# A change to a kernel

A Trainium2 kernel in raw Bass. Each change is traced through the code before it is run; then its result is given, and at the end why.

## The inputs

From the reference program:

~~~python
kernel_name = 'mk_prb_d1_jaxref_r8_ecc7ff'
_drawn_inputs = setup_inputs
def setup_inputs(seed: int=0):
    np.random.seed(seed)
    _w = jnp.asarray
    def _L0_attn_setup():
        import jax, jax.numpy as jnp
        import numpy as np
        D_MODEL = 256
        N_HEADS = 16
        N_KV = 4
        GROUP = N_HEADS // N_KV
        D_K = D_MODEL // N_HEADS
        D_V = D_MODEL // N_KV
        THETA = 10000.0
        Q_DIM = N_HEADS * D_K
        K_DIM = N_KV * D_K
        V_DIM = N_KV * D_V
        def _apply_rope(t, sin, cos):
            half = t.shape[-1] // 2
            x1, x2 = (t[..., :half], t[..., half:])
            rot = jnp.concatenate([-x2, x1], axis=-1)
            return t * cos + rot * sin
        key = jax.random.key(seed)
        k1, k2, k3 = jax.random.split(key, 3)
        x = jax.random.normal(k1, (2, 256, D_MODEL), dtype=jnp.float32)
        W_attn = jax.random.normal(k2, (D_MODEL, Q_DIM + K_DIM + V_DIM), dtype=jnp.float32) * 0.02
        W_out = jax.random.normal(k3, (N_HEADS * D_V, D_MODEL), dtype=jnp.float32) * 0.02
        b_out = jnp.zeros((D_MODEL,), dtype=jnp.float32)
        return {'x': x, 'W_attn': W_attn, 'W_out': W_out, 'b_out': b_out}
    _L0_attn_in = _L0_attn_setup()
    def _L0_ffn_setup():
        import jax, jax.numpy as jnp
        import numpy as np
        H, I, E, K = (256, 512, 8, 2)
        B, S = (1, 256)
        def _silu_mul(gu):
            d = gu.shape[-1] // 2
            return jax.nn.silu(gu[..., :d]) * gu[..., d:]
        key = jax.random.key(seed)
        ks = jax.random.split(key, 6)
        w_scale = 0.02
        return {'x': jax.random.normal(ks[0], (B, S, H), jnp.float32), 'gate_w': jax.random.normal(ks[1], (H, E), jnp.float32) * w_scale, 'base_gate_up': jax.random.normal(ks[2], (H, 2 * I), jnp.float32) * w_scale, 'base_down': jax.random.normal(ks[3], (I, H), jnp.float32) * w_scale, 'expert_gate_up': jax.random.normal(ks[4], (E, H, 2 * I), jnp.float32) * w_scale, 'expert_down': jax.random.normal(ks[5], (E, I, H), jnp.float32) * w_scale}
    _L0_ffn_in = _L0_ffn_setup()
    _d = {'L0_attn_x': _L0_attn_in['x'], 'L0_attn_W_attn': _L0_attn_in['W_attn'], 'L0_attn_W_out': _L0_attn_in['W_out'], 'L0_attn_b_out': _L0_attn_in['b_out'], 'L0_ffn_gate_w': _L0_ffn_in['gate_w'], 'L0_ffn_base_gate_up': _L0_ffn_in['base_gate_up'], 'L0_ffn_base_down': _L0_ffn_in['base_down'], 'L0_ffn_expert_gate_up': _L0_ffn_in['expert_gate_up'], 'L0_ffn_expert_down': _L0_ffn_in['expert_down']}
    _x0 = _d['L0_attn_x']
    _d['L0_attn_x'] = jax.random.normal(jax.random.fold_in(jax.random.key(seed), 1), (2, 1024, 256), dtype=_x0.dtype)
    del _x0
    return _d
def setup_inputs(seed=0):
    import zlib
    import numpy as np
    out = dict(_drawn_inputs(seed))
    spreads = {'L0_attn_b_out': (0.0, 0.789)}
    factors = {'L0_attn_W_attn': 8.0,
     'L0_attn_W_out': 8.0,
     'L0_ffn_gate_w': 3.873,
     'L0_ffn_expert_gate_up': 3.336,
     'L0_ffn_expert_down': 3.34,
     'L0_ffn_base_gate_up': 8.0,
     'L0_ffn_base_down': 8.0}
    for name, (base, spread) in spreads.items():
        noise = np.random.default_rng([zlib.crc32(name.encode()), seed]).standard_normal(out[name].shape)
        drawn = base * np.exp(spread * noise) if base else spread * noise
        out[name] = jnp.asarray(drawn.astype(out[name].dtype))
    for name, factor in factors.items():
        out[name] = (out[name] * factor).astype(out[name].dtype)
    return out
~~~

## The kernel

This version passes the check below. Parts that the changes do not touch are left out, as marked.

~~~python
from contextlib import ExitStack
import concourse.bass as bass
import concourse.mybir as mybir
P = 128
B, L, D = 2, 1024, 256
NH, NKV, DK, DV = 16, 4, 16, 64
E, I = 8, 512
TOK = B * L
NT = TOK // P
TB = L // P
KC = D // P
IC = I // P
NHK = NH + NKV
QK_COLS = NHK * DK
VG_COLS = NKV * DV + E
# ... lines 16 to 22 stand in the diff
GROUPS = B * NKV
QH = 512
QT = QH // P
UNITS = GROUPS * 2 * (L // QH)
EPS = 1e-5
SCALE = DK ** -0.5
C_ID, C_TRI, C_COS, C_SIN = 0, 128, 256, 384
# ... lines 30 to 33 left out
def build(nc, x, w_attn, w_out, b_out, gate_w, base_gu, base_dn, exp_gu, exp_dn, consts, out):
    F32, F32R, I32 = mybir.dt.float32, mybir.dt.float32r, mybir.dt.int32
    ALU, ACT, AX = mybir.AluOpType, mybir.ActivationFunctionType, mybir.AxisListType
    ds = bass.ds
    ctx = ExitStack()
# ... lines 39 to 44 stand in the diff
        yd = nc.dram_tensor("yd", (ROWS, D), F32, kind="Internal").ap()
        qd = nc.dram_tensor("qd", ((GROUPS + 1) * 2 * L, P), F32, kind="Internal").ap()
        kd = nc.dram_tensor("kd", ((GROUPS // 2 + 1) * L, 2 * ST), F32, kind="Internal").ap()
        vd = nc.dram_tensor("vd", ((GROUPS // 2 + 1) * L, 2 * DV), F32, kind="Internal").ap()
        cd = nc.dram_tensor("cd", ((UNITS + 1) * P, QH), F32, kind="Internal").ap()
        cst = sb("cst", [P, C_ALL])
        zero = sb("zero", [P, D])
        ones = sb("ones", [P, P])
        bias = sb("bias", [P, D])
        ident = cst[:, C_ID:C_ID + P]
        tri = cst[:, C_TRI:C_TRI + P]
# ... lines 56 to 66 stand in the diff
        ctx_nrm = big[:, 13312:14336].rearrange("p (r q) -> p r q", r=2)
        den = big[:, 14336:14848]
        rden = big[:, 14848:15360]
        y_pick = big[:, 15360:15360 + NT * 2 * D].rearrange("p (t s d) -> p t s d", t=NT, s=2)
        ct = big[:, 23552:27648].rearrange("p (r c q) -> p r c q", r=4, c=8)
        mid = sb("mid", [P, 4608])
        xs = mid[:, 0:NT * D].rearrange("p (t d) -> p t d", d=D)
# ... lines 74 to 84 stand in the diff
        rope_b = wrk[:, 3712:4352].rearrange("p (r h c) -> p r h c", r=2, h=NHK)
        roped = wrk[:, 4352:4992].rearrange("p (r h c) -> p r h c", r=2, h=NHK)
# ... lines 87 to 93 stand in the diff
        fy = wrk[:, 2560:2560 + 2 * D].rearrange("p (r d) -> p r d", r=2)
        fa = wrk[:, 3072:3072 + 2 * D].rearrange("p (r d) -> p r d", r=2)
        fb = wrk[:, 3584:3584 + 2 * D].rearrange("p (r d) -> p r d", r=2)
        xt_in = sb("xt_in", [P, 2, D])
        xT = sb("xT", [P, 2, D])
# ... lines 99 to 106 left out
        r_eq = sb("r_eq", [P, NT * E * E])
# ... lines 108 to 112 left out
        cum = sb("cum", [P, 2, 8 + NT, E])
        cumt = sb("cumt", [P, 2, 4 + E])
        ntl = sb("ntl", [P, E])
        slotf = sb("slotf", [P, NT, E])
# ... lines 117 to 128 stand in the diff
        s_bn, s_mv, s_veps, s_std, s_rstd = sem("bn_done"), sem("mv_done"), sem("veps_done"), sem("std_done"), sem("rstd_done")
        a_xn = sem("a_xn_ready")
        a_xl = sem("a_xn_tile")
        a_xtp, a_xt = sem("a_xT_in_psum"), sem("a_xT_ready")
        a_qk, a_vg = sem("a_qk_in_psum"), sem("a_vg_in_psum")
        a_vev = sem("a_v_evacuated")
        a_ra, a_rb = sem("a_rope_cos"), sem("a_rope_sin")
        a_ro, a_hi, a_lo = sem("a_roped"), sem("a_high_part"), sem("a_low_part")
        a_qst = [sem(f"a_qkv_stored{i}") for i in range(2)]
        r_ch, r_sel, r_cnt, r_d, r_e, r_pos = sem("r_chain"), sem("r_selected"), sem("r_counted"), sem("r_diff"), sem("r_exp"), sem("r_pos_ready")
        s_disp = sem("rows_dispatched")
        f_xl = [sem(f"f_x_loaded{i}") for i in range(2)]
        f_xtp, f_xt = sem("f_xT_in_psum"), sem("f_xT_ready")
        f_g, f_u, f_th, f_s, f_h = sem("f_gate_in_psum"), sem("f_up_in_psum"), sem("f_tanh"), sem("f_gate_silu"), sem("f_hidden")
        f_htp, f_ht, f_y, f_ye = sem("f_hT_in_psum"), sem("f_hT_ready"), sem("f_y_in_psum"), sem("f_y_evacuated")
        f_ys = [sem(f"f_y_stored{i}") for i in range(2)]
        t_q = [sem(f"t_q_loaded{i}") for i in range(4)]
        t_k, t_v = sem("t_k_loaded"), [sem(f"t_v_loaded{i}") for i in range(2)]
# ... lines 147 to 179 left out
        FILL_AGO = [3, 2, 4, 3, 3, 2, 4, 3]
        def misc_of(lu, slot):
            return [n for l, n in BODY if l == lu and SLOT[n] == slot]
# ... lines 183 to 195 stand in the diff
            sp.dma_start(cst[:, :], consts).then_inc(s_cst, 16)
            xv = x.rearrange("b (t p) d -> p (b t) d", p=P)
            for j in range(4):
                sp.dma_start(xs[:, 4 * j:4 * j + 4, :], xv[:, 4 * j:4 * j + 4, :]).then_inc(s_x[j], 16)
            sp.dma_start(w_in[:, :, 0:QK_COLS + NKV * DV], w_attn.rearrange("(k p) n -> p k n", p=P)).then_inc(s_win, 16)
            sp.dma_start(w_in[:, :, QK_COLS + NKV * DV:], gate_w.rearrange("(k p) n -> p k n", p=P)).then_inc(s_win, 16)
            sp.dma_start(bias[:, :], b_out.partition_broadcast(P)).then_inc(s_bias, 16)
            for b in range(B):
# ... lines 204 to 206 left out
                with sp.Fori(0, TB // 2) as i:
                    for h in range(2):
# ... lines 209 to 211 left out
                        sp.dma_start(vb[ds(row, P), :, :], v_out[:, h, :].rearrange("p (c d) -> p c d", c=NKV // 2)).then_inc(a_qst[h], 16)
# ... lines 213 to 278 left out
            for t in range(NT):
                b, tb = divmod(t, TB)
                half, q0 = divmod(tb, QT)
# ... lines 282 to 291 left out
                sp.dma_start(ct[:, t % 4, :, :], src[half, :, :, q0 * P:(q0 + 1) * P]).then_inc(o_ct[t % 4], 16)
# ... lines 293 to 297 left out
        def _(pool):
            nc.gpsimd.memset(zero[:, :], 0.0).then_inc(s_mem, 1)
            nc.gpsimd.memset(ones[:, :], 1.0).then_inc(s_mem, 1)
            nc.gpsimd.memset(stack[:, :, :, MCOL:], 0.0).then_inc(s_mem, 1)
            pool.wait_ge(s_mem, 3)
# ... lines 303 to 310 stand in the diff
            for b in range(B):
                with pool.Fori(0, TB // 2 - b) as i:
                    for h in range(2):
# ... lines 314 to 316 left out
                        nc.gpsimd.tensor_tensor(xt_in[:, h:h + 1, :], xs[:, ds(t + 2, 1), :], zero[:, :].unsqueeze(1), ALU.add).then_inc(a_xl, 1)
                        pool.wait_ge(a_hi, 2 * t + 2)
                        nc.gpsimd.tensor_tensor(stack[:, h, 0:NH, 2 * DK:3 * DK].bitcast(F32R), roped[:, h, 0:NH, :],
                                                stack[:, h, 0:NH, 0:DK], ALU.subtract).then_inc(a_lo, 1)
                        nc.gpsimd.tensor_tensor(stack[:, h, NH:, DK:2 * DK].bitcast(F32R), roped[:, h, NH:, :],
                                                stack[:, h, NH:, 0:DK], ALU.subtract).then_inc(a_lo, 1)
            for t in (NT - 2, NT - 1):
                h = t % 2
                pool.wait_ge(a_hi, 2 * t + 2)
                nc.gpsimd.tensor_tensor(stack[:, h, 0:NH, 2 * DK:3 * DK].bitcast(F32R), roped[:, h, 0:NH, :],
                                        stack[:, h, 0:NH, 0:DK], ALU.subtract).then_inc(a_lo, 1)
                nc.gpsimd.tensor_tensor(stack[:, h, NH:, DK:2 * DK].bitcast(F32R), roped[:, h, NH:, :],
                                        stack[:, h, NH:, 0:DK], ALU.subtract).then_inc(a_lo, 1)
# ... lines 330 to 341 stand in the diff
            nc.gpsimd.memset(k_nat[:, :, 2 * ST:], 0.0).then_inc(t_kpad, 1)
            nc.gpsimd.memset(v_nat[:, 1, :, :], 0.0).then_inc(t_set, 1)
            pool.wait_ge(f_y, NF)
            nc.gpsimd.memset(acc[:, 1, :, :, :], 1.0).then_inc(t_set, 1)
            pool.sem_inc(t_add, 6)
            with pool.Fori(0, UNITS // 8) as it:
                for lu in range(8):
                    u2 = lu % 2
                    for a, (first, kt) in enumerate([(0, 1), (2, 3), (None, 4), (None, 5), (None, 6), (None, 7)]):
                        pool.wait_ge(t_e, at(it, lu, 8, kt + 3))
                        o = acc[:, u2, a % 2, :, :]
                        if first is None:
                            pool.wait_ge(t_add, at(it, lu, 6, 6 + a - 1))
                            nc.gpsimd.tensor_tensor(o, o, probs[:, kt, :, :], ALU.add).then_inc(t_add, 1)
                        else:
# ... lines 357 to 361 left out
                            nc.gpsimd.tensor_tensor(o, probs[:, first, :, :], probs[:, kt, :, :], ALU.add).then_inc(t_add, 1)
            for h in range(2):
                pool.wait_ge(f_ys[h], YS_ALL[h])
            for t in range(NT):
                for s in range(2):
                    pool.indirect_dma_start(y_pick[:, t, s, :], None, yd,
                                            bass.IndirectOffsetOnAxis(ap=pos[:, s, t:t + 1], axis=0)).then_inc(o_y[t % 4], 16)
                if t >= 3:
# ... lines 370 to 381 stand in the diff
                act.sem_inc(t_cst[h], 16)
                act.sem_inc(o_st[h], 16)
            act.sem_inc(t_e, 2)
            act.sem_inc(t_pv, 5)
            act.sem_inc(t_nrm, 2)
            def std_of(q):
                act.wait_ge(s_veps, q + 1)
# ... lines 389 to 397 stand in the diff
            def a_xT_out(t, h):
                act.wait_ge(a_xtp, t + 1)
                act.wait_ge(a_vg, t + 1)
                nc.scalar.activation(xT[:, h, :], bank[5 * h][:, 0:D], ACT.Copy).then_inc(a_xt, 1)
            def a_out(t, h, stored):
# ... lines 403 to 405 left out
                nc.scalar.activation(lg[:, ds(t, 1), :], bank[3 + h][:, NKV * DV:VG_COLS].unsqueeze(1), ACT.Copy).then_inc(a_vev, 1)
                act.wait_ge(a_ro, t + 3)
                nc.scalar.activation(stack[:, h, 0:NH, 0:2 * DK].rearrange("p h (c k) -> p h c k", c=2).bitcast(F32R),
                                     roped[:, h, 0:NH, :].unsqueeze(2).to_broadcast([P, NH, 2, DK]), ACT.Copy).then_inc(a_hi, 1)
                nc.scalar.activation(stack[:, h, NH:, 0:4 * DK].rearrange("p h (c k) -> p h c k", c=2)[:, :, :, 0:DK].bitcast(F32R),
                                     roped[:, h, NH:, :].unsqueeze(2).to_broadcast([P, NKV, 2, DK]), ACT.Copy).then_inc(a_hi, 1)
            a_xT_out(0, 0)
            for q in range(4):
                if q in (1, 2):
                    std_of(q + 1)
                with act.Fori(0, 2 - q // 3) as i:
                    for h in range(2):
# ... lines 418 to 423 stand in the diff
            act.dma_start(qd[GROUPS * 2 * L:, :].rearrange("(k p) d -> p k d", p=P),
                          zero[:, 0:P].unsqueeze(1).to_broadcast([P, 2 * L // P, P])).then_inc(s_zero, 16)
            act.dma_start(kd[GROUPS // 2 * L:, :].rearrange("(k p) d -> p k d", p=P),
                          zero[:, 0:2 * ST].unsqueeze(1).to_broadcast([P, L // P, 2 * ST])).then_inc(s_zero, 16)
            act.dma_start(vd[GROUPS // 2 * L:, :].rearrange("(k p) d -> p k d", p=P),
# ... lines 429 to 441 stand in the diff
            tanh(0, 0)
            ev_xT(1, 1)
            def act_step(n, h):
                tanh(n, h)
                ev_hT(n - 1, 1 - h)
                act.wait_ge(f_u, n)
                ev_xT(n + 1, 1 - h)
            for n in range(1, 5):
                act_step(n, n % 2)
                if n == 3:
                    act.wait_ge(r_d, 1)
                    nc.scalar.activation(wts[:, 1, :], wts[:, 0, :], ACT.Exp).then_inc(r_e, 1)
# ... lines 454 to 465 stand in the diff
            def ev_misc(it, lu, name):
                act.wait_ge(t_misc, misc_index(it, lu, name) + 1)
                if name == "T1":
                    dst = QT1[:, (lu + 3) % 2, :]
# ... lines 470 to 478 left out
                nc.scalar.activation(dst, ps_misc, ACT.Copy).then_inc(t_miscev, 1)
            ADDS = [1, 1, 2, 2, 3, 4, 5, 6]
            def act_gap(n, gap):
                item, _ = gaps.get((n, gap), ((0, 0), None))
                if isinstance(item[1], str):
# ... lines 484 to 497 stand in the diff
                    for m in range(4):
                        for name in misc_of(lu, 2 * m):
                            ev_misc(it, lu, name)
# ... lines 501 to 506 left out
                        if m == 0:
                            act.wait_ge(t_pv, at(it, lu, 8, 8))
                            act.wait_ge(t_nrm, at(it, lu, 1, 1))
                            nc.scalar.activation(ctx_raw[:, (lu + 1) % 2, :], ps_ctx, ACT.Copy).then_inc(t_cev, 1)
# ... lines 511 to 525 left out
        def _(dve):
            def layer_norm(q):
                tiles = range(4 * q, 4 * q + 4)
# ... lines 529 to 545 left out
            dve.wait_ge(s_cst, 16)
            for q in range(4):
                if q in (1, 2):
                    layer_norm(q + 1)
                with dve.Fori(0, 2) as i:
                    for h in range(2):
# ... lines 552 to 558 left out
                        nc.vector.tensor_tensor(rope_a[:, h, :, :], qk, cs, ALU.mult).then_inc(a_ra, 1)
                        nc.vector.tensor_tensor(rope_b[:, h, :, 0:H2], qk[:, :, H2:], sn[:, :, 0:H2], ALU.mult).then_inc(a_rb, 1)
                        nc.vector.tensor_tensor(rope_b[:, h, :, H2:], qk[:, :, 0:H2], sn[:, :, H2:], ALU.mult).then_inc(a_rb, 1)
                        dve.wait_ge(a_ra, t + 1)
# ... lines 563 to 568 stand in the diff
            def gate_up(n, h):
# ... lines 570 to 578 stand in the diff
            steps = [0]
            def link(ins):
                steps[0] += 1
# ... lines 582 to 588 stand in the diff
            tot = bank[7][:, NT * E:2 * NT * E].rearrange("p (t e) -> p t e", e=E)
            c_end, x_end = 0, 1
            gt4 = r_gt[:, :].rearrange("p (t e f) -> p t e f", e=E, f=E)
            eq4 = r_eq[:, :].rearrange("p (t e f) -> p t e f", e=E, f=E)
# ... lines 593 to 621 left out
            def route_tiles():
# ... lines 623 to 629 left out
                for sh in (1, 2, 4):
                    link(V.tensor_tensor(cumt[:, 1 - s2, 4:], cumt[:, s2, 4:], cumt[:, s2, 4 - sh:4 + E - sh], ALU.add))
                    s2 = 1 - s2
            def route_experts():
                cm2 = r_eq[:, 0:XTILES * E].rearrange("p (k e) -> p k e", e=E)
# ... lines 635 to 641 stand in the diff
                link(V.tensor_tensor(slotf[:, :, :], cum[:, c_end, 8:, :], tmp[:, :, :], ALU.subtract))
                link(V.tensor_tensor(slotf[:, :, :], slotf[:, :, :], pre, ALU.add))
                link(V.tensor_tensor(slotf[:, :, :], slotf[:, :, :], ntl[:, :].unsqueeze(1).to_broadcast([P, NT, E]), ALU.add))
            def route_positions():
                for s in range(2):
                    link(V.tensor_tensor(tmp[:, :, :], sel[:, s, :, :], slotf[:, :, :], ALU.mult))
                    link(V.tensor_reduce(posf[:, s, :], tmp[:, :, :], AX.X, ALU.add))
# ... lines 649 to 656 stand in the diff
                part()
            n0 = len(between)
# ... lines 659 to 665 stand in the diff
                dve.wait_ge(t_p1, at(it, lu + 2, 16, j + 1))
                V.tensor_reduce(mpart[:, lu % 2, j:j + 1], ps_misc if it is None else bank[FILL_BANK[j % 8]], AX.X, ALU.max).then_inc(t_red, 1)
# ... lines 668 to 676 left out
            def normalise(it, lu):
                dve.wait_ge(t_rd, at(it, lu, 4, 4))
                dve.wait_ge(t_cev, at(it, lu, 1, 1))
                dve.wait_ge(t_cst[(lu + 1) % 2], 16 * (lu // 2) + 16 if it is None else it * 64 + (16 * (lu // 2) + 16))
                V.tensor_tensor(ctx_nrm[:, (lu + 1) % 2, :], ctx_raw[:, (lu + 1) % 2, :], rden, ALU.mult).then_inc(t_nrm, 1)
            def total(it, lu):
                dve.wait_ge(t_add, at(it, lu, 6, 6))
                a = acc[:, (lu - 1) % 2, :, :, :]
                V.tensor_tensor(a[:, 0, :, :], a[:, 0, :, :], a[:, 1, :, :], ALU.add).then_inc(t_sum, 1)
            def dve_gap(n, gap):
                item, _ = gaps.get((n, gap), ((0, ""), None))
                if not isinstance(item[1], str):
                    reduce(None, *item)
# ... lines 690 to 705 stand in the diff
            with dve.Fori(0, UNITS // 8) as it:
                for lu in range(8):
# ... lines 708 to 742 left out
        def _(pe):
            mm = nc.tensor.matmul
            tr = nc.tensor.transpose
            pe.wait_ge(s_cst, 16)
            pe.wait_ge(s_win, 32)
            def a_xT_in(t, h):
                pe.wait_ge(a_xl, t + 1)
                for k in range(KC):
                    last = tr(bank[5 * h][:, k * P:(k + 1) * P], xt_in[:, h, k * P:(k + 1) * P], ident)
                last.then_inc(a_xtp, 1)
            def a_project(t, h):
                pe.wait_ge(a_xt, t + 1)
                pe.wait_ge(a_ro, t + 1)
                for k in range(KC):
                    last = mm(bank[1 + h][:, 0:QK_COLS], xT[:, h, k * P:(k + 1) * P], w_in[:, k, 0:QK_COLS],
                              start=k == 0, stop=k == KC - 1)
                last.then_inc(a_qk, 1)
                for k in range(KC):
                    last = mm(bank[3 + h][:, 0:VG_COLS], xT[:, h, k * P:(k + 1) * P], w_in[:, k, QK_COLS:],
                              start=k == 0, stop=k == KC - 1)
                last.then_inc(a_vg, 1)
# ... lines 764 to 775 left out
            def x_T(n, h, l):
                if l is None:
# ... lines 778 to 791 stand in the diff
                for k in range(IC):
                    last = tr(bank[5][:, k * P:(k + 1) * P], hid[:, h, k * P:(k + 1) * P], ident)
# ... lines 794 to 838 stand in the diff
                    pe.wait_ge(t_red, at(it, lu + 2, 16, 4 * ((SLOT[name] + 1) // 2) - 1))
                if name == "T1":
                    v = lu + 3
                    cnt = v // 4 * 16 + 16 if it is None else it * 32 + (v // 4 * 16 + 16)
                    pe.wait_ge(t_q[v % 4], cnt)
                    for j in range(QT):
                        last = tr(ps_misc[:, j * P:(j + 1) * P], q_nat[:, v % 4, j, :], ident)
                elif name == "T2":
                    v = lu + 1
                    pe.wait_ge(t_negm, at(it, v, 1, 1))
                    for j in range(QT):
                        last = tr(ps_misc[:, j * P:(j + 1) * P], q_nat[:, v % 4, j, :], ident)
                elif name == "DEN":
                    pe.wait_ge(t_sum, at(it, lu, 1, 1))
                    for e in range(2):
                        last = mm(ps_misc[e * DV:(e + 1) * DV, :], ones[:, 0:DV], acc[:, (lu - 1) % 2, 0, e, :],
                                  start=True, stop=True)
                else:
# ... lines 857 to 861 left out
                    for j in range(QT):
                        last = tr(ps_misc[:, j * P:(j + 1) * P], k_nat[:, (k % 2) * QT + j, c0:c0 + P], ident)
# ... lines 864 to 875 left out
            def scores(it, lu, kt):
# ... lines 877 to 880 left out
                for e in range(2):
                    last = mm(ps_s[kt % 2][:, e * 512:(e + 1) * 512], KT[:, g2, e, kt * P:(kt + 1) * P], QT2[:, lu % 2, :],
                              start=True, stop=True)
                last.then_inc(t_s, 1)
            def weighted(it, lu, kt, start, stop):
                g2 = lu // 4 % 2
                for e in range(2):
                    last = mm(ps_ctx[e * DV:(e + 1) * DV, :], v_nat[:, g2, kt, :], probs[:, kt, e, :], start=start, stop=stop)
                last.then_inc(t_pv, 1)
            def pe_gap(n, gap):
                item, before = gaps.get((n, gap), (None, None))
                if item is None:
                    return
                if before is not None and not isinstance(before[1], str):
                    pe.wait_ge(t_red, at(None, before[0] + 2, 16, before[1] + 1))
                elif before is not None:
                    pe.wait_ge(t_miscev, misc_index(None, *before) + 1)
                if isinstance(item[1], str):
                    misc(None, *item)
                else:
                    fill(None, *item)
# ... lines 902 to 922 stand in the diff
            pe.wait_ge(f_ye, NF)
            pe.wait_ge(t_set, 4)
# ... lines 925 to 956 left out
            for e in range(2):
                last = mm(ps_misc[e * DV:(e + 1) * DV, :], ones[:, 0:DV], acc[:, 1, 0, e, :], start=True, stop=True)
            last.then_inc(t_misc, 1)
            pe.wait_ge(o_w, 16)
            for t in range(NT):
# ... lines 962 to 965 left out
                for c in range(PAIRS):
                    last = mm(bank[h][:, 0:D], ct[:, t % 4, c, :], wo[:, c, :], start=c == 0, stop=c == PAIRS - 1)
                last.then_inc(o_mm, 1)
    return nc
def make_consts():
# ... lines 971 to 977 left out
    def tiles(a):
# ... lines 979 to 996 left out
        args.append(nc.dram_tensor(name, a.shape, mybir.dt.from_np(a.dtype), kind="ExternalInput").ap())
# ... lines 998 to 1003 left out
~~~

## The check

Each version is built for the chip and then run in the instruction-level simulator with its race detector on. The run must end, and the outputs must be finite and agree with the reference within bounds. A version can fail by a data race, a semaphore race, a deadlock, NaN or inf, wrong values, a read of memory that it has not written, or a refusal by the build. The simulator fills memory that was never written with NaN and refuses most reads of bytes that still belong to an earlier tile.

## Change 1, to the kernel above

~~~diff
--- before.py
+++ after.py
@@ -16,7 +16,8 @@
 XTILES = 2 * NT + E - 1
 NF = NT + XTILES
 ROWS = NF * P
-TAIL = 12
+RING = 4
+TAIL = 16
 ST = 64
 MCOL = 48
 PAIRS = NH // 2
@@ -39,6 +40,10 @@
     with ctx:
         def sb(name, shape, dt=F32):
             return ctx.enter_context(nc.sbuf_tensor(name, shape, dt))
+        def sb_both(name, shape):
+            with nc.sbuf_tensor(name + "_r", shape, F32R) as as_r:
+                pass
+            return sb(name, shape), as_r
         def sem(name):
             return ctx.enter_context(nc.semaphore(name))
         xd = nc.dram_tensor("xd", (ROWS, D), F32, kind="Internal").ap()
@@ -56,11 +61,9 @@
         cosT = cst[:, C_COS:C_COS + TB * DK].rearrange("p (t d) -> p t d", d=DK)
         sinT = cst[:, C_SIN:C_SIN + TB * DK].rearrange("p (t d) -> p t d", d=DK)
         tie = cst[:, C_TIE:C_TIE + E * E].rearrange("p (e f) -> p e f", f=E)
-        big = sb("big", [P, (E + 1) * (KC * 2 * I + IC * D)])
-        n_gu = (E + 1) * KC * 2 * I
-        w_gu = big[:, 0:n_gu]
-        w_dn = big[:, n_gu:n_gu + (E + 1) * IC * D]
         GU, DN = KC * 2 * I, IC * D
+        WS = GU + DN
+        big, ring = sb_both("big", [P, RING * 2 * WS + WS])
         probs = big[:, 0:8 * 2 * QH].rearrange("p (k h q) -> p k h q", k=8, h=2)
         acc = big[:, 8192:12288].rearrange("p (u a h q) -> p u a h q", u=2, a=2, h=2)
         ctx_raw = big[:, 12288:13312].rearrange("p (r q) -> p r q", r=2)
@@ -74,11 +77,19 @@
         q_nat = mid[:, 0:4 * QT * P].rearrange("p (r t c) -> p r t c", r=4, t=QT)
         k_nat = mid[:, 2048:2048 + TB * 3 * ST].rearrange("p (t c) -> p t c", t=TB)
         v_nat = mid[:, 3584:3584 + 2 * TB * DV].rearrange("p (r t d) -> p r t d", r=2, t=TB)
-        KT = sb("KT", [P, 2, 2, L], F32R)
-        QT1 = sb("QT1", [P, 2, QH], F32R)
-        QT2 = sb("QT2", [P, 2, QH], F32R)
-        w_in = sb("w_in", [P, KC, QK_COLS + VG_COLS])
-        wrk = sb("wrk", [P, 2 * (NHK * ST + NKV * DV + 3 * QK_COLS)])
+        KT_raw, KT = sb_both("KT", [P, 2, 2, L])
+        QT_raw, QTs = sb_both("QT", [P, 4, QH])
+        QT1 = QTs[:, 0:2, :]
+        QT2 = QTs[:, 2:4, :]
+        base_gu_w = KT[:, :, :, :].rearrange("p a b c -> p (a b c)")
+        base_dn_w = QTs[:, :, :].rearrange("p a c -> p (a c)")
+        base_gu_raw = KT_raw[:, :, :, :].rearrange("p a b c -> p (a b c)")
+        base_dn_raw = QT_raw[:, :, :].rearrange("p a c -> p (a c)")
+        w_in, w_in_r = sb_both("w_in", [P, KC, QK_COLS + VG_COLS])
+        hidT_lo = w_in_r[:, :, :].rearrange("p k n -> p (k n)")[:, 0:2 * I].rearrange("p (r c) -> p r c", r=2)
+        xT_hi = sb("xT_hi", [P, 2, D], F32R)
+        xT_lo = sb("xT_lo", [P, 2, D], F32R)
+        wrk, wrk_r = sb_both("wrk", [P, 2 * (NHK * ST + NKV * DV + 3 * QK_COLS)])
         stack = wrk[:, 0:2560].rearrange("p (r h c) -> p r h c", r=2, h=NHK)
         v_out = wrk[:, 2560:3072].rearrange("p (r c) -> p r c", r=2)
         rope_a = wrk[:, 3072:3712].rearrange("p (r h c) -> p r h c", r=2, h=NHK)
@@ -87,7 +98,7 @@
         gate_t = wrk[:, 0:1024].rearrange("p (r c) -> p r c", r=2)
         gate_s = wrk[:, 1024:2048].rearrange("p (r c) -> p r c", r=2)
         hid = wrk[:, 2048:3072].rearrange("p (r c) -> p r c", r=2)
-        hidT = wrk[:, 3072:4096].rearrange("p (r c) -> p r c", r=2)
+        hidT_hi = wrk_r[:, 3072:4096].rearrange("p (r c) -> p r c", r=2)
         y_sb = wrk[:, 4096:4608].rearrange("p (r c) -> p r c", r=2)
         wo = wrk[:, 0:8 * D].rearrange("p (c d) -> p c d", c=8)
         fx = wrk[:, 2048:2048 + 2 * D].rearrange("p (r d) -> p r d", r=2)
@@ -117,12 +128,17 @@
         posf = sb("posf", [P, 2, NT])
         pos = sb("pos", [P, 2, NT], I32)
         etf = sb("etf", [P, XTILES])
-        etab = sb("etab", [P, 2 + XTILES], I32)
+        eslot = sb("eslot", [P, XTILES], I32)
+        eready = sb("eready", [P, XTILES], I32)
+        efree = sb("efree", [P, E - RING], I32)
         ps_s = [ctx.enter_context(nc.psum_tensor(f"ps_s{i}", [P, 2 * 512], F32)) for i in range(2)]
         ps = [ctx.enter_context(nc.psum_tensor(f"ps{i}", [P, 512], F32)) for i in range(4, 8)]
         bank = [ps_s[0][:, 0:512], ps_s[0][:, 512:1024], ps_s[1][:, 0:512], ps_s[1][:, 512:1024]] + [p[:, :] for p in ps]
         ps_ctx, ps_misc = bank[6], bank[7]
-        s_cst, s_win, s_wbase, s_wexp, s_bias = sem("cst_in"), sem("w_in_in"), sem("w_base_in"), sem("w_experts_in"), sem("bias_in")
+        s_cst, s_win, s_wbase, s_bias = sem("cst_in"), sem("w_in_in"), sem("w_base_in"), sem("bias_in")
+        s_wexp = [sem(f"w_expert_in{i}") for i in range(2)]
+        w_hi, w_split, b_hi, b_split = sem("w_high_parts"), sem("w_expert_split"), sem("w_base_high"), sem("w_base_split")
+        r_tab, f_xtl, f_htl = sem("r_tables_ready"), sem("f_xT_low_ready"), sem("f_hT_low_ready")
         s_x = [sem(f"x_in{i}") for i in range(4)]
         s_mem = sem("constants_set")
         s_zero = sem("scratch_zeroed")
@@ -183,13 +199,18 @@
         def at(it, lu, per, plus=0):
             return per * lu + plus if it is None else it * (8 * per) + (per * lu + plus)
         YS_ALL = [16 + 16 * ((NF + 1 - h) // 2) for h in range(2)]
+        def base_part(q):
+            third = slice(q * DN, (q + 1) * DN) if q < 2 else slice(0, DN)
+            low = slice(third.start + (GU if q < 2 else DN), third.stop + (GU if q < 2 else DN))
+            raw, w = (base_gu_raw, base_gu_w) if q < 2 else (base_dn_raw, base_dn_w)
+            return raw[:, low], w[:, third], w[:, low]
         fills = [[(lu, j) for j in range(16)] for lu in (-2, -1)]
         items = PRO[:6] + fills[0] + PRO[6:] + fills[1]
         gaps = {}
         g = 0
         for k, item in enumerate(items):
-            gaps[divmod(4 * (NF - TAIL) + g, 4)] = (item, items[k - 1] if k else None)
-            g += 1 if k >= 6 else 2
+            gaps[divmod(3 * (NF - TAIL) + g, 3)] = (item, items[k - 1] if k else None)
+            g += 1
         block = ctx.enter_context(nc.Block())
         @block.sync
         def _(sp):
@@ -303,8 +324,7 @@
             nc.gpsimd.memset(stack[:, :, NH:, MCOL:MCOL + 1], 1.0).then_inc(s_mem, 1)
             nc.gpsimd.memset(cum[:, :, :, :], 0.0).then_inc(s_mem, 1)
             nc.gpsimd.memset(cumt[:, :, :], 0.0).then_inc(s_mem, 1)
-            nc.gpsimd.memset(etab[:, 0:2], E).then_inc(s_mem, 1)
-            pool.wait_ge(s_mem, 7)
+            pool.wait_ge(s_mem, 6)
             pool.wait_ge(a_xn, 2)
             for t in range(2):
                 nc.gpsimd.tensor_scalar(xt_in[:, t, :], xs[:, t, :], 1.0, 0.0, ALU.mult, ALU.add).then_inc(a_xl, 1)
@@ -330,12 +350,31 @@
             for t in range(2):
                 pool.wait_ge(a_xtp, NT - 1 + t)
                 nc.gpsimd.tensor_scalar(xt_in[:, t, :], xs[:, t, :], 1.0, 0.0, ALU.mult, ALU.add).then_inc(a_xl, 1)
+            def split(e):
+                o = e % RING * 2 * WS
+                hi, lo, raw = ring[:, o:o + WS], ring[:, o + WS:o + 2 * WS], big[:, o + WS:o + 2 * WS]
+                pool.wait_ge(s_wexp[e // RING], 32 * (e % RING + 1))
+                nc.gpsimd.tensor_scalar(hi, raw, 1.0, 0.0, ALU.mult, ALU.add).then_inc(w_hi, 1)
+                pool.wait_ge(w_hi, e + 1)
+                nc.gpsimd.tensor_tensor(lo, raw, hi.bitcast(F32), ALU.subtract).then_inc(w_split, 1)
+            for e in range(RING):
+                split(e)
             pool.wait_ge(s_zero, 16 * 7)
             pool.wait_ge(r_pos, 2)
             for t in range(NT):
                 for s in range(2):
                     pool.indirect_dma_start(xd, bass.IndirectOffsetOnAxis(ap=pos[:, s, t:t + 1], axis=0),
                                             xs[:, t, :], None).then_inc(s_disp, 16)
+            pool.wait_ge(r_tab, 3)
+            for e in range(RING, E):
+                tiles = pool.value_load(efree[0:1, e - RING:e - RING + 1], min_val=NT, max_val=NF)
+                pool.wait_ge(f_y, tiles)
+                o = e % RING * 2 * WS + WS
+                pool.dma_start(big[:, o:o + GU].rearrange("p (k n) -> p k n", k=KC),
+                               exp_gu[e].rearrange("(k p) n -> p k n", p=P)).then_inc(s_wexp[1], 16)
+                pool.dma_start(big[:, o + GU:o + WS].rearrange("p (k n) -> p k n", k=IC),
+                               exp_dn[e].rearrange("(k p) n -> p k n", p=P)).then_inc(s_wexp[1], 16)
+                split(e)
             pool.wait_ge(s_disp, 16 * 2 * NT)
             pool.wait_ge(f_xtp, NT)
             nc.gpsimd.memset(k_nat[:, :, 0:ST], 0.0).then_inc(t_kpad, 1)
@@ -370,12 +409,12 @@
                     pool.wait_ge(o_y[(t - 3) % 4], 32 * ((t - 3) // 4 + 1))
         @block.scalar
         def _(act):
-            def load_gu(e):
-                act.dma_start(w_gu[:, ds(e * GU, GU)].rearrange("p (k n) -> p k n", k=KC),
-                              exp_gu[ds(e, 1), :, :].rearrange("e (k p) n -> p (e k) n", p=P)).then_inc(s_wexp, 16)
-            def load_dn(e):
-                act.dma_start(w_dn[:, ds(e * DN, DN)].rearrange("p (k n) -> p k n", k=IC),
-                              exp_dn[ds(e, 1), :, :].rearrange("e (k p) n -> p (e k) n", p=P)).then_inc(s_wexp, 16)
+            def load_expert(e):
+                o = e * 2 * WS + WS
+                act.dma_start(big[:, o:o + GU].rearrange("p (k n) -> p k n", k=KC),
+                              exp_gu[e].rearrange("(k p) n -> p k n", p=P)).then_inc(s_wexp[0], 16)
+                act.dma_start(big[:, o + GU:o + WS].rearrange("p (k n) -> p k n", k=IC),
+                              exp_dn[e].rearrange("(k p) n -> p k n", p=P)).then_inc(s_wexp[0], 16)
             for h in range(2):
                 act.sem_inc(a_qst[h], 16)
                 act.sem_inc(f_ys[h], 16)
@@ -389,9 +428,9 @@
                 nc.scalar.activation(std[:, 4 * q:4 * q + 4], veps[:, 4 * q:4 * q + 4], ACT.Sqrt).then_inc(s_std, 1)
             std_of(0)
             std_of(1)
-            act.dma_start(w_gu[:, E * GU:].rearrange("p (k n) -> p k n", k=KC),
+            act.dma_start(base_gu_raw[:, GU:].rearrange("p (k n) -> p k n", k=KC),
                           base_gu.rearrange("(k p) n -> p k n", p=P)).then_inc(s_wbase, 16)
-            act.dma_start(w_dn[:, E * DN:].rearrange("p (k n) -> p k n", k=IC),
+            act.dma_start(base_dn_raw[:, DN:].rearrange("p (k n) -> p k n", k=IC),
                           base_dn.rearrange("(k p) n -> p k n", p=P)).then_inc(s_wbase, 16)
             act.sem_inc(a_vg, 2)
             act.sem_inc(a_ro, 2)
@@ -418,6 +457,12 @@
                         t = i * 2 + (4 * q + h)
                         a_xT_out(t + 1, 1 - h)
                         a_out(t, h, i * 48 + (16 + 96 * q))
+                if q < 3:
+                    raw, hi, _ = base_part(q)
+                    act.wait_ge(s_wbase, 32)
+                    nc.scalar.activation(hi, raw, ACT.Copy).then_inc(b_hi, 1)
+                if q in (1, 2):
+                    load_expert(q - 1)
             a_xT_out(NT - 1, 1)
             a_out(NT - 2, 0, 16 + 48 * (NT // 2 - 1))
             a_out(NT - 1, 1, 16 + 48 * (NT // 2 - 1))
@@ -429,13 +474,13 @@
                           zero[:, 0:2 * DV].unsqueeze(1).to_broadcast([P, L // P, 2 * DV])).then_inc(s_zero, 16)
             def ev_xT(n, h):
                 act.wait_ge(f_xtp, n + 1)
-                nc.scalar.activation(xT[:, h, :], bank[0][:, 0:D], ACT.Copy).then_inc(f_xt, 1)
+                nc.scalar.activation(xT_hi[:, h, :], bank[0][:, 0:D], ACT.Copy).then_inc(f_xt, 1)
             def tanh(n, h):
                 act.wait_ge(f_g, n + 1)
                 nc.scalar.activation(gate_t[:, h, :], bank[1 + 2 * h], ACT.Tanh, scale=0.5).then_inc(f_th, 1)
             def ev_hT(n, h):
                 act.wait_ge(f_htp, n + 1)
-                nc.scalar.activation(hidT[:, h, :], bank[5], ACT.Copy).then_inc(f_ht, 1)
+                nc.scalar.activation(hidT_hi[:, h, :], bank[5], ACT.Copy).then_inc(f_ht, 1)
             ev_xT(0, 0)
             for h in range(2):
                 act.wait_ge(a_qst[h], 16 + 48 * (NT // 2))
@@ -454,12 +499,9 @@
                 k0, k1 = XTILES * (n - 1) // 4, XTILES * n // 4
                 act.dma_start(xd[TOK + k0 * P:TOK + k1 * P, :].rearrange("(k p) d -> p k d", p=P),
                               zero[:, :].unsqueeze(1).to_broadcast([P, k1 - k0, D])).then_inc(s_zero, 16)
-            with act.Fori(0, E // 2) as i:
-                for h in range(2):
-                    load_gu(i * 2 + h)
-                    load_dn(i * 2 + h)
-                    act_step(i * 2 + (5 + h), 1 - h)
-            n0 = 5 + E
+                if n > 2:
+                    load_expert(n - 1)
+            n0 = 5
             with act.Fori(0, (NF - TAIL - n0) // 2) as i:
                 for h in range(2):
                     act_step(i * 2 + (n0 + h), 1 - h)
@@ -484,14 +526,13 @@
                     ev_misc(None, *item)
             for n in range(NF - TAIL, NF):
                 tanh(n, n % 2)
+                ev_hT(n - 1, 1 - n % 2)
                 act_gap(n, 0)
-                ev_hT(n - 1, 1 - n % 2)
                 act_gap(n, 1)
-                act_gap(n, 2)
                 if n + 1 < NF:
                     act.wait_ge(f_u, n)
                     ev_xT(n + 1, 1 - n % 2)
-                act_gap(n, 3)
+                act_gap(n, 2)
             ev_hT(NF - 1, (NF - 1) % 2)
             with act.Fori(0, UNITS // 8) as it:
                 for lu in range(8):
@@ -563,6 +604,10 @@
                         dve.wait_ge(a_rb, 2 * t + 2)
                         dve.wait_ge(a_qst[h], i * 48 + (16 + 96 * q))
                         nc.vector.tensor_tensor(roped[:, h, :, :], rope_a[:, h, :, :], rope_b[:, h, :, :], ALU.add).then_inc(a_ro, 1)
+                if q < 3:
+                    raw, hi, lo = base_part(q)
+                    dve.wait_ge(b_hi, q + 1)
+                    nc.vector.tensor_tensor(lo, raw, hi.bitcast(F32), ALU.subtract).then_inc(b_split, 1)
             def gate_silu(n, h):
                 dve.wait_ge(f_th, n + 1)
                 V.scalar_tensor_tensor(gate_s[:, h, :], gate_t[:, h, :], 1.0, bank[1 + 2 * h], ALU.add, ALU.mult).then_inc(f_s, 1)
@@ -570,9 +615,12 @@
                 dve.wait_ge(f_s, n + 1)
                 dve.wait_ge(f_u, n + 1)
                 V.scalar_tensor_tensor(hid[:, h, :], gate_s[:, h, :], 0.5, bank[2 + 2 * h], ALU.mult, ALU.mult).then_inc(f_h, 1)
-            def gate(n, h):
-                gate_silu(n, h)
-                gate_up(n, h)
+            def low_xT(n, h):
+                dve.wait_ge(f_xt, n + 1)
+                V.tensor_tensor(xT_lo[:, h, :], bank[0][:, 0:D], xT_hi[:, h, :].bitcast(F32), ALU.subtract).then_inc(f_xtl, 1)
+            def low_hT(n, h):
+                dve.wait_ge(f_ht, n + 1)
+                V.tensor_tensor(hidT_lo[:, h, :], bank[5], hidT_hi[:, h, :].bitcast(F32), ALU.subtract).then_inc(f_htl, 1)
             def ev_y(n, h):
                 dve.wait_ge(f_y, n + 1)
                 V.tensor_copy(y_sb[:, h, :], bank[6][:, 0:D]).then_inc(f_ye, 1)
@@ -582,7 +630,7 @@
                 ins.then_inc(r_ch, 1)
                 dve.wait_ge(r_ch, steps[0])
             dve.wait_ge(a_vev, NT)
-            dve.wait_ge(s_mem, 7)
+            dve.wait_ge(s_mem, 6)
             V = nc.vector
             full = [P, NT, E, E]
             pre = bank[7][:, 0:NT * E].rearrange("p (t e) -> p t e", e=E)
@@ -635,7 +683,12 @@
                 link(V.tensor_tensor(cm2, cumt[:, x_end, 4:].unsqueeze(1).to_broadcast([P, XTILES, E]),
                                      cst[:, C_TIX:C_TIX + XTILES].unsqueeze(2).to_broadcast([P, XTILES, E]), ALU.is_le))
                 link(V.tensor_reduce(etf[:, :], cm2, AX.X, ALU.add))
-                link(V.tensor_scalar(etab[:, 2:], etf[:, :], float(E - 1), None, ALU.min))
+                link(V.tensor_scalar(etf[:, :], etf[:, :], float(E - 1), None, ALU.min))
+                eq = r_eq[:, 0:XTILES]
+                link(V.tensor_scalar(eq, etf[:, :], float(RING), -float(RING), ALU.is_ge, ALU.mult))
+                V.tensor_tensor(eslot[:, :], etf[:, :], eq, ALU.add).then_inc(r_tab, 1)
+                V.tensor_scalar(eready[:, :], etf[:, :], 1.0, None, ALU.add).then_inc(r_tab, 1)
+                V.tensor_scalar(efree[:, :], cumt[:, x_end, 4:4 + E - RING], float(NT), None, ALU.add).then_inc(r_tab, 1)
             def route_slots():
                 link(V.tensor_tensor(ntl[:, :], cumt[:, x_end, 4:], ntl[:, :], ALU.subtract))
                 link(V.tensor_scalar(ntl[:, :], ntl[:, :], float(P), float(TOK), ALU.mult, ALU.add))
@@ -649,8 +702,13 @@
                     V.tensor_copy(pos[:, s, :], posf[:, s, :]).then_inc(r_pos, 1)
             between = [route_rank, route_rank2, route_select, route_counts, route_tiles, route_slots, route_positions,
                        route_experts, route_weights]
+            low_xT(0, 0)
             for n, part in enumerate(between):
-                gate(n, n % 2)
+                gate_silu(n, n % 2)
+                if n:
+                    low_hT(n - 1, (n - 1) % 2)
+                gate_up(n, n % 2)
+                low_xT(n + 1, (n + 1) % 2)
                 if n:
                     dve.wait_ge(f_ys[(n - 1) % 2], (n - 1) // 2 * 16 + 16)
                     ev_y(n - 1, (n - 1) % 2)
@@ -659,7 +717,10 @@
             with dve.Fori(0, (NF - TAIL - n0) // 2) as i:
                 for h in range(2):
                     n = i * 2 + (n0 + h)
-                    gate(n, (n0 + h) % 2)
+                    gate_silu(n, (n0 + h) % 2)
+                    low_hT(n - 1, (n0 + h - 1) % 2)
+                    gate_up(n, (n0 + h) % 2)
+                    low_xT(n + 1, (n0 + h - 1) % 2)
                     dve.wait_ge(f_ys[(n0 + h - 1) % 2], i * 16 + ((n0 + h - 1) // 2 * 16 + 16))
                     ev_y(n - 1, (n0 + h - 1) % 2)
             def reduce(it, lu, j):
@@ -690,16 +751,20 @@
                     if item[1] == 15:
                         negmax(None, item[0])
             for n in range(NF - TAIL, NF):
+                gate_silu(n, n % 2)
+                low_hT(n - 1, (n - 1) % 2)
                 dve_gap(n, 0)
-                gate_silu(n, n % 2)
+                gate_up(n, n % 2)
                 dve_gap(n, 1)
-                gate_up(n, n % 2)
-                dve_gap(n, 2)
+                if n + 1 < NF:
+                    low_xT(n + 1, (n + 1) % 2)
                 dve.wait_ge(f_ys[(n - 1) % 2], (n - 1) // 2 * 16 + 16)
                 ev_y(n - 1, (n - 1) % 2)
-                dve_gap(n, 3)
+                dve_gap(n, 2)
+            low_hT(NF - 1, (NF - 1) % 2)
             dve.wait_ge(f_ys[(NF - 1) % 2], (NF - 1) // 2 * 16 + 16)
             ev_y(NF - 1, (NF - 1) % 2)
+            dve.wait_ge(w_split, E)
             V.memset(probs[:, 6, :, :], 1.0).then_inc(t_set, 1)
             V.memset(probs[:, 7, :, :], 1.0).then_inc(t_set, 1)
             dve.wait_ge(t_set, 4)
@@ -778,14 +843,26 @@
                     pe.wait_ge(a_xl, NT + n + 1)
                 else:
                     pe.wait_ge(f_xl[h], l)
-                pe.wait_ge(f_xt, n)
+                if not (isinstance(n, int) and n == 0):
+                    pe.wait_ge(f_xt, n)
+                    pe.wait_ge(f_xtl, n)
                 for k in range(KC):
                     last = tr(bank[0][:, k * P:(k + 1) * P], xt_in[:, h, k * P:(k + 1) * P], ident)
                 last.then_inc(f_xtp, 1)
+            BASE = None
             def up(n, h, half, e):
+                pe.wait_ge(f_xt, n + 1)
+                pe.wait_ge(f_xtl, n + 1)
                 for k in range(KC):
-                    last = mm(bank[1 + 2 * h + half], xT[:, h, k * P:(k + 1) * P],
-                              w_gu[:, ds(e * GU + (k * 2 * I + half * I), I)], start=k == 0, stop=k == KC - 1)
+                    o = k * 2 * I + half * I
+                    if e is BASE:
+                        hi, lo = base_gu_w[:, o:o + I], base_gu_w[:, GU + o:GU + o + I]
+                    else:
+                        hi, lo = ring[:, ds(e * (2 * WS) + o, I)], ring[:, ds(e * (2 * WS) + (WS + o), I)]
+                    x_hi, x_lo = xT_hi[:, h, k * P:(k + 1) * P], xT_lo[:, h, k * P:(k + 1) * P]
+                    for j, (a, b) in enumerate([(x_hi, hi), (x_hi, lo), (x_lo, hi)]):
+                        last = mm(bank[1 + 2 * h + half], a, b,
+                                  start=k == 0 and j == 0, stop=k == KC - 1 and j == 2)
                 last.then_inc((f_g, f_u)[half], 1)
             def h_T(n, h):
                 pe.wait_ge(f_h, n + 1)
@@ -794,45 +871,54 @@
                 last.then_inc(f_htp, 1)
             def down(n, h, e):
                 pe.wait_ge(f_ht, n + 1)
+                pe.wait_ge(f_htl, n + 1)
                 for k in range(IC):
-                    last = mm(bank[6][:, 0:D], hidT[:, h, k * P:(k + 1) * P], w_dn[:, ds(e * DN + k * D, D)],
-                              start=k == 0, stop=k == IC - 1)
+                    o = k * D
+                    if e is BASE:
+                        hi, lo = base_dn_w[:, o:o + D], base_dn_w[:, DN + o:DN + o + D]
+                    else:
+                        hi, lo = ring[:, ds(e * (2 * WS) + (GU + o), D)], ring[:, ds(e * (2 * WS) + (WS + GU + o), D)]
+                    h_hi, h_lo = hidT_hi[:, h, k * P:(k + 1) * P], hidT_lo[:, h, k * P:(k + 1) * P]
+                    for j, (a, b) in enumerate([(h_hi, hi), (h_hi, lo), (h_lo, hi)]):
+                        last = mm(bank[6][:, 0:D], a, b,
+                                  start=k == 0 and j == 0, stop=k == IC - 1 and j == 2)
                 last.then_inc(f_y, 1)
             def step(n, h, xl, e, e_before):
-                pe.wait_ge(f_xt, n + 1)
                 up(n, h, 0, e)
                 h_T(n - 1, 1 - h)
                 up(n, h, 1, e)
                 x_T(n + 1, 1 - h, xl)
-                pe.wait_ge(f_ye, n - 1) if not isinstance(n, int) or n > 1 else None
+                if not (isinstance(n, int) and n == 1):
+                    pe.wait_ge(f_ye, n - 1)
                 down(n - 1, 1 - h, e_before)
-            pe.wait_ge(a_xl, NT + 1)
-            for k in range(KC):
-                last = tr(bank[0][:, k * P:(k + 1) * P], xt_in[:, 0, k * P:(k + 1) * P], ident)
-            last.then_inc(f_xtp, 1)
-            pe.wait_ge(f_xt, 1)
-            pe.wait_ge(s_wbase, 32)
-            up(0, 0, 0, E)
-            up(0, 0, 1, E)
+            x_T(0, 0, None)
+            pe.wait_ge(b_split, 3)
+            up(0, 0, 0, BASE)
+            up(0, 0, 1, BASE)
             x_T(1, 1, None)
             for n in range(1, 4):
-                step(n, n % 2, 16 * ((n + 1) // 2), E, E)
+                step(n, n % 2, 16 * ((n + 1) // 2), BASE, BASE)
             pe.wait_ge(r_sel, 1)
             pe.wait_ge(s_mem, 2)
             sflat = sel[:, 2, :, :].rearrange("p t e -> p (t e)")
             mm(bank[7][:, 0:NT * E], tri, sflat, start=True, stop=True)
             mm(bank[7][:, NT * E:2 * NT * E], ones[:, :], sflat, start=True, stop=True).then_inc(r_cnt, 1)
-            step(4, 0, 32, E, E)
+            step(4, 0, 32, BASE, BASE)
             with pe.Fori(0, (NT - 6) // 2) as i:
                 for h in range(2):
-                    step(i * 2 + (5 + h), 1 - h, i * 16 + 48, E, E)
-            pe.wait_ge(s_wexp, 16 * 2 * E)
-            pe.wait_ge(r_pos, 2)
-            with pe.Fori(0, (NF - TAIL - NT + 1) // 2) as i:
+                    step(i * 2 + (5 + h), 1 - h, i * 16 + 48, BASE, BASE)
+            step(NT - 1, 1, 16 * (NT // 2), BASE, BASE)
+            pe.wait_ge(r_tab, 3)
+            def slot_of(k):
+                return pe.value_load(eslot[0:1, k] if isinstance(k, slice) else eslot[0:1, ds(k, 1)], min_val=0, max_val=RING - 1)
+            def wait_expert(k):
+                pe.wait_ge(w_split, pe.value_load(eready[0:1, k] if isinstance(k, slice) else eready[0:1, ds(k, 1)], min_val=1, max_val=E))
+            wait_expert(slice(0, 1))
+            step(NT, 0, 16 * (NT // 2), slot_of(slice(0, 1)), BASE)
+            with pe.Fori(0, (NF - TAIL - NT - 1) // 2) as i:
                 for h in range(2):
-                    e0 = pe.value_load(etab[0:1, ds(i * 2 + h, 1)], min_val=0, max_val=E)
-                    e1 = pe.value_load(etab[0:1, ds(i * 2 + (h + 1), 1)], min_val=0, max_val=E)
-                    step(i * 2 + (NT - 1 + h), 1 - h, i * 16 + 16 * (NT // 2), e1, e0)
+                    wait_expert(i * 2 + (1 + h))
+                    step(i * 2 + (NT + 1 + h), 1 - h, i * 16 + 16 * (NT // 2 + 1), slot_of(i * 2 + (1 + h)), slot_of(i * 2 + h))
             def misc(it, lu, name):
                 pe.wait_ge(t_miscev, misc_index(it, lu, name)) if not (it is None and (lu, name) == PRO[0]) else None
                 if it is not None:
@@ -902,21 +988,19 @@
             pe.wait_ge(t_kpad, 2)
             for n in range(NF - TAIL, NF):
                 h = n % 2
-                e0 = pe.value_load(etab[0:1, n - NT + 1:n - NT + 2], min_val=0, max_val=E)
-                e1 = pe.value_load(etab[0:1, n - NT + 2:n - NT + 3], min_val=0, max_val=E)
-                pe.wait_ge(f_xt, n + 1)
+                k = n - NT
+                wait_expert(slice(k, k + 1))
+                e0, e1 = slot_of(slice(k - 1, k)), slot_of(slice(k, k + 1))
                 up(n, h, 0, e1)
+                h_T(n - 1, 1 - h)
                 pe_gap(n, 0)
-                h_T(n - 1, 1 - h)
+                up(n, h, 1, e1)
                 pe_gap(n, 1)
-                up(n, h, 1, e1)
-                pe_gap(n, 2)
                 if n + 1 < NF:
                     x_T(n + 1, 1 - h, 16 * ((n + 1) // 2))
                 pe.wait_ge(f_ye, n - 1)
                 down(n - 1, 1 - h, e0)
-                pe_gap(n, 3)
-            pe.wait_ge(f_ht, NF - 1)
+                pe_gap(n, 2)
             h_T(NF - 1, (NF - 1) % 2)
             pe.wait_ge(f_ye, NF - 1)
             down(NF - 1, (NF - 1) % 2, e1)
~~~

### Trace

1. Hunks in order.
- Constants: `RING = 4`, `TAIL` 12→16.
- `sb_both` gives an F32 and an F32R name to the same bytes, used for `big`/`ring`, `KT`, `QT`, `w_in`, `wrk`.
- Views: base weights in `KT`/`QT`, `hidT_lo` in `w_in`, `hidT_hi` in `wrk`, new `xT_hi`/`xT_lo`.
- `etab` becomes `eslot`, `eready`, `efree`.
- Semaphores: `s_wexp` becomes a pair; `w_hi`, `w_split`, `b_hi`, `b_split`, `r_tab`, `f_xtl`, `f_htl` are new.
- `base_part`; `gaps` with three gaps per tile.
- Pool: `s_mem` 7→6, `split(e)`, reload of experts 4 to 7.
- ACT: `load_expert`, base high parts, high parts of xT and hT (banks 0 and 5), tail order.
- DVE: base low parts, `low_xT`, `low_hT`, tables, `w_split` wait.
- PE: three-product matmuls, `wait_expert`, `slot_of`, new loop bounds.

2. Sizes. GU = 2·2·512 = 2048, DN = 4·256 = 1024, WS = 3072. The old `big` is 9·3072 = 27648 floats; the new one is 4·6144 + 3072 = 27648. `KT` stays 4096 floats and `QT` 2048. Growth is the two xT parts (4096 bytes) plus small tables. Some allocations are left out, so the total cannot be formed. The farthest slot read is 3·6144 + 6144 = 24576, inside 27648.

3. Who writes the base halves? DMA fills `base_gu_raw[:, GU:]` and `base_dn_raw[:, DN:]`. ACT waits `s_wbase` 32, which is the total of both loads, so no partial count matters. For q=0, raw is 2048:3072 and high is 0:1024; q=1 gives 3072:4096 and 1024:2048; q=2 gives 1024:2048 and 0:1024 of `QT`. DVE waits `b_hi, q + 1` before writing the low part over raw. PE waits `b_split` 3. All bytes exist before `up(0, 0, 0, BASE)`. The matmul operands are F32R on both sides, written through F32R names.

4. Can two readers or a writer collide on bank 0 or 5? ACT reads bank 0 in `ev_xT`; DVE reads it after `f_xt, n + 1`; PE's next `x_T` waits both `f_xt, n` and `f_xtl, n`. For bank 5, `low_hT` waits `f_ht, n + 1`. `h_T(n)` comes after `down(n-1)`, which waits `f_ht, n` and `f_htl, n`. Both banks close on these waits.

5. Loop counts. NF = 16 + 39 = 55, so the tail begins at 39. ACT loops 17 times for tiles 5 to 38; DVE 15 times for 9 to 38; PE does 5 to 14, then 15, 16, then 11 trips for 17 to 38. Trip n=17 waits `f_xl[0]` at 16·9 = 144 for tile 18, which is right; n=18 waits 144 on `f_xl[1]` for tile 19. Slots at n=17 are k=1 and k=0 before it. At n=38, k=22 and 21; the tail continues at k=23. Removing the `etab` memset leaves six `s_mem` increments, matching 6.

6. Does the steady step cycle? In step n, PE issues gate(n), hT(n-1), up(n), xT(n+1), down(n-1). ACT does tanh(n), hT(n-1), xT(n+1). DVE does silu(n), low hT(n-1), gate_up(n), low xT(n+1), y(n-1). Each wait looks to an item earlier in the other lists, so no cycle appears. `hidT_lo` reuses `w_in` only after `dve.wait_ge(a_vev, NT)`, past the last projection.

7. Can the ring reload hang? `efree` is 16 plus the inclusive tile count through expert e-4, and Pool waits `f_y` for it. The last down of that expert is issued in the next tile's step, after its `wait_expert`. That hangs only if three following experts have no tile. Pool also reaches `t_kpad` only after `split(7)`, while PE waits `t_kpad` with `f_y` at 38. This needs 16 + cum(3) ≤ 38, so cum(3) ≤ 22. With 4096 assignments over eight random experts, cum(3) is about 16 to 20. Neither looks met for these inputs.

8. Who increments `s_wexp[0]`? `load_expert(e)` issues two ACT DMAs of 16 each, for e = 0, 1, 2, 3, so four pairs share one semaphore. Experts 0 and 1 are issued under `if q in (1, 2): load_expert(q - 1)`; 2 and 3 under `if n > 2: load_expert(n - 1)`. No ACT wait on `s_wexp[0]`, `w_hi` or `w_split` separates these loads.

9. Who waits? Pool's `pool.wait_ge(s_wexp[e // RING], 32 * (e % RING + 1))` asks 32, 64, 96, 128. Only 128 is the full total. At the wait for 32, expert 0 has two DMAs (32) and expert 1 has two more, issued with nothing ordering them behind expert 0's completion. Sixteen increments from expert 1 plus sixteen from expert 0 also make 32, with expert 0's data partly in flight.

10. Does issue order on the ACT queue rescue it? The Trainium skill's DMA page says completion is not FIFO per issuing engine, and that two DMAs in flight on one semaphore let an intermediate wait pass early, since each of up to 16 engines posts its own increment. So it does not. Does another wait prove completion? Before `split(0)` Pool waits on `s_mem`, `a_xtp`, `a_hi` and layer-norm signals, none derived from the expert loads. The suspicion stands: the wait for 32 can be met by different increments, and the same holds for 64 and 96. The consequence would be a split reading unlanded bytes.

11. Correction of scope: `s_wexp[1]` does not share the fault. Pool issues expert 4's pair, then `split(4)` waits 32 before expert 5's pair is issued. The values 32 to 128 are each a total of everything issued so far. Passing lines keep the same habit: `s_x[j]` has one semaphore per quarter, and the old expert load was awaited only at `16 * 2 * E`.

12. Remaining places. `eslot` subtracts 4 where etf ≥ 4, giving 0 to 3; `eready` is etf + 1; each raises `r_tab`, and PE and Pool wait 3. Overwriting a slot is covered by `pool.wait_ge(f_y, tiles)`. The `probs` memsets follow `dve.wait_ge(w_split, E)`, and Pool's `acc` memset follows `f_y, NF`. The new tail fills use bank 7 with waits on `t_red` or `t_miscev`. PE's many `value_load` calls may press on registers, but no printed line settles that.

13. Weighing. The partial waits on `s_wexp[0]` lack ordering on every schedule, and `split(0)` meets the first one early in the FFN phase. The hangs of step 7 need skewed routing and rank below it, as does a build refusal over registers. A data race on the ring bytes is the same defect seen at the data, but the semaphore wait is its first point. The forecast is a semaphore race at Pool's wait for expert 0.

Verdict before the run: it fails with a semaphore race (chance of passing: 20 in 100).

### Result

The version failed with a semaphore race.

~~~text
SemaphoreRace: Pool (I-755) waits for semaphore $104 w_expert_in0 >= 32, which can be met by Activation (I-1515) (incremented it to 16), Activation (I-1516) (incremented it to 32) and also by Activation (I-1576) (incremented it to 48), Activation (I-1577) (incremented it to 64): on hardware the wait may pass after either.
~~~

## Trying a fix

Steps 8 to 10 found this: Pool's `$104 w_expert_in0 >= 32` for expert 0 can be met by Activation I-1576 and I-1577, expert 1's loads, instead of I-1515 and I-1516. The repair must give each expert in flight its own count, without delaying loads.

~~~diff
--- before.py
+++ after.py
@@ -137,5 +137,5 @@
         ps_ctx, ps_misc = bank[6], bank[7]
         s_cst, s_win, s_wbase, s_bias = sem("cst_in"), sem("w_in_in"), sem("w_base_in"), sem("bias_in")
-        s_wexp = [sem(f"w_expert_in{i}") for i in range(2)]
+        s_wexp = [sem(f"w_expert_in{i}") for i in range(RING + 1)]
         w_hi, w_split, b_hi, b_split = sem("w_high_parts"), sem("w_expert_split"), sem("w_base_high"), sem("w_base_split")
         r_tab, f_xtl, f_htl = sem("r_tables_ready"), sem("f_xT_low_ready"), sem("f_hT_low_ready")
@@ -354,5 +354,5 @@
                 o = e % RING * 2 * WS
                 hi, lo, raw = ring[:, o:o + WS], ring[:, o + WS:o + 2 * WS], big[:, o + WS:o + 2 * WS]
-                pool.wait_ge(s_wexp[e // RING], 32 * (e % RING + 1))
+                pool.wait_ge(s_wexp[min(e, RING)], 32 * (max(e - RING, 0) + 1))
                 nc.gpsimd.tensor_scalar(hi, raw, 1.0, 0.0, ALU.mult, ALU.add).then_inc(w_hi, 1)
                 pool.wait_ge(w_hi, e + 1)
@@ -372,7 +372,7 @@
                 o = e % RING * 2 * WS + WS
                 pool.dma_start(big[:, o:o + GU].rearrange("p (k n) -> p k n", k=KC),
-                               exp_gu[e].rearrange("(k p) n -> p k n", p=P)).then_inc(s_wexp[1], 16)
+                               exp_gu[e].rearrange("(k p) n -> p k n", p=P)).then_inc(s_wexp[RING], 16)
                 pool.dma_start(big[:, o + GU:o + WS].rearrange("p (k n) -> p k n", k=IC),
-                               exp_dn[e].rearrange("(k p) n -> p k n", p=P)).then_inc(s_wexp[1], 16)
+                               exp_dn[e].rearrange("(k p) n -> p k n", p=P)).then_inc(s_wexp[RING], 16)
                 split(e)
             pool.wait_ge(s_disp, 16 * 2 * NT)
@@ -413,7 +413,7 @@
                 o = e * 2 * WS + WS
                 act.dma_start(big[:, o:o + GU].rearrange("p (k n) -> p k n", k=KC),
-                              exp_gu[e].rearrange("(k p) n -> p k n", p=P)).then_inc(s_wexp[0], 16)
+                              exp_gu[e].rearrange("(k p) n -> p k n", p=P)).then_inc(s_wexp[e], 16)
                 act.dma_start(big[:, o + GU:o + WS].rearrange("p (k n) -> p k n", k=IC),
-                              exp_dn[e].rearrange("(k p) n -> p k n", p=P)).then_inc(s_wexp[0], 16)
+                              exp_dn[e].rearrange("(k p) n -> p k n", p=P)).then_inc(s_wexp[e], 16)
             for h in range(2):
                 act.sem_inc(a_qst[h], 16)
~~~

Experts 0 to 3 each raise their own semaphore by 32, and `split` waits for that whole total, so no other expert's load can meet it. Experts 4 to 7 share the fifth semaphore, whose next pair Pool issues only after the wait for the pair before. Three more semaphores are needed, a small risk. A larger risk is a later fault that this race hid, in the ring reload or the tail. Chance of passing: 66 in 100.

The patched version passed the check.

The run confirms that the patched version passes the whole check; it was not run on a chip. The patch cures the fault and adds no wait, so no overlap or part of the change is given up; the cost is three semaphores. "The repair must give each expert in flight its own count" is too strong: Pool waiting for 128 on `s_wexp[0]` before the first `split` would also close it. The `s_wexp[RING]` hunks only move a sound count and were not tested alone.

## Why change 1 failed

The deciding rule is in the message and in the Trainium skill's DMA page: completion is not FIFO per issuing engine, and with two DMAs in flight on one semaphore a partial wait can pass early. Before the change the experts' loads were awaited only at `16 * 2 * E`, the whole sum, which no subset reaches. By that page a chip could be harmed too: `split(0)` could read bytes that had not landed.

The trace in hindsight. Steps 8 to 10 decided it, and they hold. Step 10's claim about Pool's earlier waits rests partly on lines left out. Step 7's "about 16 to 20" is an estimate. The failing run settled only the wait on expert 0; the waits for 64 and 96 were open by the code in the same way, and no run showed them alone. The patched version keeps the ring reload, its `f_y` order and the `value_load` calls, and it built and ran to the end. So the hang of step 7 and the register doubt of step 12 did not come about with these inputs; more skewed routing was not tried.

To carry over. When several DMAs share a semaphore, look at the increments that a wait does not count. Each is safe if it is ordered after the wait, or after the increments that the wait counts. If it is ordered after neither, the wait does not tell which load has landed; waits on other signals between the two issues, as ACT has here, do not help unless they give that order. Give each load group its own semaphore, wait for the whole sum, or issue the next group only after the wait for the one before, as Pool does for experts 4 to 7.
